# Cross-attention kernel: earlier mask preparation at start-up, and probability sums of the last group moved from GpSimd to VectorE with a reordered tail

A Trainium2 kernel in raw Bass, reviewed for correctness before it was run.

## The reference

~~~python
import numpy as np
import jax
import jax.numpy as jnp
def _softmax(x, axis=-1):
    return jax.nn.softmax(x, axis=axis)
def _gelu(x):
    return jax.nn.gelu(x, approximate=True)
def _silu(x):
    return jax.nn.silu(x)
def _sigmoid(x):
    return jax.nn.sigmoid(x)
def _layernorm(x, axis=-1, eps=1e-05):
    m = jnp.mean(x, axis=axis, keepdims=True)
    v = jnp.var(x, axis=axis, keepdims=True)
    return (x - m) / jnp.sqrt(v + eps)
def _scatter_add(tgt, idx, src, axis=0):
    return tgt.at[idx].add(src)
def _segment_sum(src, seg, n):
    return jax.ops.segment_sum(src, seg, n)
kernel_name = 'mk_xattn_seq_d1_seqx_r2_7c8501'
def setup_inputs(seed: int=0):
    np.random.seed(seed)
    _w = jnp.asarray
    def _rec_inputs():
        import jax
        import jax.numpy as jnp
        _rk = jax.random.key(seed)
        x = -0.0002928 + 1 * jax.random.normal(jax.random.fold_in(_rk, 1), (8, 512, 1024), jnp.float32)
        _lenS = 512 - jax.random.randint(jax.random.fold_in(_rk, 7), (8,), 0, max(1, 512 // 4) + 1, jnp.int32)
        _lenS2 = 512 - jax.random.randint(jax.random.fold_in(_rk, 8), (8,), 0, max(1, 512 // 4) + 1, jnp.int32)
        _ctx_2048P = jax.random.normal(jax.random.fold_in(_rk, 12), (8, 16, 1024), jnp.float32)
        _ctx_2048c = jax.random.dirichlet(jax.random.fold_in(_rk, 512), 0.3 * jnp.ones((16,), jnp.float32), (8, 512))
        _ctx_2048t = jnp.einsum('bsk,bkd->bsd', _ctx_2048c, _ctx_2048P)
        _ctx_2048t = _ctx_2048t * jax.lax.rsqrt(jnp.mean(jnp.square(_ctx_2048t)) + 1e-12) * 0.953939
        ctx_2048 = -1.39393e-06 + 0.999914 * (_ctx_2048t + 0.3 * jax.random.normal(jax.random.fold_in(_rk, 612), (8, 512, 1024), jnp.float32))
        _validS = jnp.arange(512)[None, :] < _lenS[:, None]
        _validS2 = jnp.arange(512)[None, :] < _lenS2[:, None]
        _causal = jnp.tril(jnp.ones((512, 512), dtype=bool))
        mask_Bx1x2048_bf1 = jnp.ones((8, 1, 1024), dtype=bool)
        return (x, ctx_2048, mask_Bx1x2048_bf1)
    x, ctx_2048, mask_Bx1x2048_bf1 = _rec_inputs()
    def _L0_xattn_setup():
        import jax, jax.numpy as jnp
        import numpy as np
        import math
        N_HEADS = 16
        EPS = 1e-05
        def _masked_instance_norm(x, mask):
            m = mask.astype(x.dtype)
            x = x * m
            n_valid = jnp.sum(m, axis=-1, keepdims=True)
            mean = jnp.sum(x, axis=-1, keepdims=True) / n_valid
            var = jnp.sum(x * x, axis=-1, keepdims=True) / n_valid - mean * mean
            x = (x - mean) / jnp.sqrt(jax.nn.relu(var) + EPS)
            return x * m
        key = jax.random.key(seed)
        ks = jax.random.split(key, 8)
        bs, c, t1, t2 = (2, 512, 1024, 1024)
        s = 1.0 / math.sqrt(c)
        return {'x': jax.random.normal(ks[0], (bs, c, t1), jnp.float32), 'mask': jnp.ones((bs, 1, t1), jnp.bool_), 'kv': jax.random.normal(ks[1], (bs, c, t2), jnp.float32), 'kv_mask': jnp.ones((bs, 1, t2), jnp.bool_), 'Wq': jax.random.normal(ks[2], (c, c), jnp.float32) * s, 'bq': jnp.zeros((c,), jnp.float32), 'Wk': jax.random.normal(ks[3], (c, c), jnp.float32) * s, 'bk': jnp.zeros((c,), jnp.float32), 'Wv': jax.random.normal(ks[4], (c, c), jnp.float32) * s, 'bv': jnp.zeros((c,), jnp.float32)}
    _L0_xattn_all = _L0_xattn_setup()
    _L0_xattn_in = {k: v for k, v in _L0_xattn_all.items() if k in ('Wq', 'bq', 'Wk', 'bk', 'Wv', 'bv')}
    del _L0_xattn_all
    return {'x': x, 'ctx_2048': ctx_2048, 'mask_Bx1x2048_bf1': mask_Bx1x2048_bf1, 'L0_xattn_Wq': _L0_xattn_in['Wq'], 'L0_xattn_bq': _L0_xattn_in['bq'], 'L0_xattn_Wk': _L0_xattn_in['Wk'], 'L0_xattn_bk': _L0_xattn_in['bk'], 'L0_xattn_Wv': _L0_xattn_in['Wv'], 'L0_xattn_bv': _L0_xattn_in['bv']}
def reference(x, ctx_2048, mask_Bx1x2048_bf1, L0_xattn_Wq, L0_xattn_bq, L0_xattn_Wk, L0_xattn_bk, L0_xattn_Wv, L0_xattn_bv):
    import jax
    import jax.numpy as jnp
    def _L0_xattn_ref(x, mask, kv, kv_mask, Wq, bq, Wk, bk, Wv, bv):
        import jax, jax.numpy as jnp
        import numpy as np
        import math
        N_HEADS = 16
        EPS = 1e-05
        def _masked_instance_norm(x, mask):
            m = mask.astype(x.dtype)
            x = x * m
            n_valid = jnp.sum(m, axis=-1, keepdims=True)
            mean = jnp.sum(x, axis=-1, keepdims=True) / n_valid
            var = jnp.sum(x * x, axis=-1, keepdims=True) / n_valid - mean * mean
            x = (x - mean) / jnp.sqrt(jax.nn.relu(var) + EPS)
            return x * m
        bs, c, t1 = x.shape
        h = N_HEADS
        d = c // h
        scale = 1.0 / math.sqrt(d)
        q = jnp.einsum('oc,bct->bot', Wq, x) + bq[None, :, None]
        k = jnp.einsum('oc,bct->bot', Wk, kv) + bk[None, :, None]
        v = jnp.einsum('oc,bct->bot', Wv, kv) + bv[None, :, None]
        q = q.reshape(bs, h, d, t1).transpose(0, 1, 3, 2)
        k = k.reshape(bs, h, d, -1)
        v = v.reshape(bs, h, d, -1).transpose(0, 1, 3, 2)
        attn = jnp.einsum('bhqd,bhdk->bhqk', q * scale, k)
        attn = jnp.where(kv_mask[:, :, None, :], attn, -jnp.inf)
        attn = jax.nn.softmax(attn, axis=-1)
        mean = jnp.einsum('bhqk,bhkd->bhqd', attn, v)
        ex2 = jnp.einsum('bhqk,bhkd->bhqd', attn, v * v)
        std = jnp.sqrt(jax.nn.relu(ex2 - mean * mean))
        mean = mean.transpose(0, 1, 3, 2).reshape(bs, c, t1)
        std = std.transpose(0, 1, 3, 2).reshape(bs, c, t1)
        xn = _masked_instance_norm(x, mask)
        out = (xn * std + mean) * mask.astype(x.dtype)
        return out
    x = _L0_xattn_ref(x, mask_Bx1x2048_bf1, ctx_2048, mask_Bx1x2048_bf1, L0_xattn_Wq, L0_xattn_bq, L0_xattn_Wk, L0_xattn_bk, L0_xattn_Wv, L0_xattn_bv)
    return x
_drawn_inputs = setup_inputs
def setup_inputs(seed=0):
    import zlib
    import numpy as np
    out = dict(_drawn_inputs(seed))
    spreads = {'L0_xattn_bq': (0.0, 0.281), 'L0_xattn_bk': (0.0, 0.8), 'L0_xattn_bv': (0.0, 0.1)}
    factors = {}
    for name, (base, spread) in spreads.items():
        noise = np.random.default_rng([zlib.crc32(name.encode()), seed]).standard_normal(out[name].shape)
        drawn = base * np.exp(spread * noise) if base else spread * noise
        out[name] = jnp.asarray(drawn.astype(out[name].dtype))
    for name, factor in factors.items():
        out[name] = (out[name] * factor).astype(out[name].dtype)
    return out
~~~

## The kernel before

This version passed the check below.

Parts that the change does not touch are left out, as marked.

~~~python
from contextlib import ExitStack
import concourse.bass as bass
from concourse import mybir
F32 = mybir.dt.float32
F32R = mybir.dt.float32r
U8 = mybir.dt.uint8
ALU = mybir.AluOpType
ACT = mybir.ActivationFunctionType
AX_X = mybir.AxisListType.X
P = 128
EPS = 1e-5
MASKED = 2.0 ** 127
def wait(eng, sem, value):
    if isinstance(value, int) and value <= 0:
        return
    eng.wait_ge(sem, value)
def settled_wait(eng, sem, value):
    wait(eng, sem, value)
    if not isinstance(value, int):
        eng.nop(nofuse=True)
class Maxima:
    HD = 32
    GH = P // HD
    QH = 512
    MASK_ROW, MAX_ROW, ROWS = 3 * HD, 3 * HD + 1, 3 * HD + 3
    MACROS = 8
    def __init__(self, nc, ctx, T, scratch):
        GH = self.GH
        self.KT = T // P
        self.scratch = scratch
        def sb(name, shape, dt):
            return ctx.enter_context(nc.sbuf_tensor(name, shape, dt))
        def psum(name, shape):
            return ctx.enter_context(nc.psum_tensor(name, shape, F32))
        def sem(name):
            return ctx.enter_context(nc.semaphore(name))
        self.q_sb = sb("q_sb", [P, GH, T], F32R)
        self.k_sb = sb("k_sb", [P, GH, T], F32R)
        self.negmax2 = sb("negmax2", [P, 2, 2, self.KT], F32)
        self.negmax = sb("negmax", [P, self.KT], F32)
        self.negmax_rows = sb("negmax_rows", [self.KT, 2, P], F32R)
        self.ones = sb("ones", [P, self.HD], F32)
        self.ident = sb("ident", [P, P], F32)
        self.qk_max = psum("qk_max", [P, 3, self.QH])
        self.pv = psum("pv", [P, 2, self.QH])
        self.ones_done = sem("ones_done")
        self.ident_in = sem("ident_in")
        self.qk_in = [sem(f"qk_in{i}") for i in range(GH)]
        self.maxrow_in = [sem(f"maxrow_in{i}") for i in range(GH)]
        self.max_ready = sem("max_ready")
        self.max_taken = sem("max_taken")
        self.negmax_done = sem("negmax_done")
        self.turned = sem("turned")
        self.rows_hi = sem("rows_hi")
        self.rows_done = sem("rows_done")
        self.score_ready = sem("score_ready")
        self.pv_taken = sem("pv_taken")
    def constants(self, pool):
        pool.memset(self.q_sb[self.MASK_ROW:self.ROWS, :, :].bitcast(F32), 1.0).then_inc(self.ones_done, 1)
        pool.wait_ge(self.ones_done, 1)
        pool.memset(self.k_sb[self.MASK_ROW:self.ROWS, :, :].bitcast(F32), 1.0).then_inc(self.ones_done, 1)
        pool.wait_ge(self.ones_done, 2)
        pool.memset(self.ones[:, :], 1.0).then_inc(self.ones_done, 1)
    def load_qk(self, sp, g, j):
        GH, HD = self.GH, self.HD
        q_hi, q_lo, k_hi, k_lo, v_t, mask_f, mask_b = self.scratch
        gg, s = g + j // GH, j % GH
        rows = bass.ds(gg * P + s * HD, HD)
        wait(sp, self.score_ready, 2 * self.MACROS * (4 * g + j - GH + 1))
        for part, (q_src, k_src) in enumerate(((q_hi, k_hi), (q_hi, k_lo), (q_lo, k_hi))):
            at = slice(part * HD, (part + 1) * HD)
            sp.dma_start(self.q_sb[at, s, :].bitcast(F32), q_src[rows, :]).then_inc(self.qk_in[s], 16)
            sp.dma_start(self.k_sb[at, s, :].bitcast(F32), k_src[rows, :]).then_inc(self.qk_in[s], 16)
        sp.dma_start(self.k_sb[self.MASK_ROW:self.MASK_ROW + 1, s, :].bitcast(F32),
                     mask_b[bass.ds(gg, 1), :]).then_inc(self.qk_in[s], 16)
    def load_maxrow(self, sp, g, j):
# ... lines 77 to 83 left out
    def max_tile(self, pe, g, j, n, half):
        s = j % self.GH
        if n == 0 and half == 0:
            pe.wait_ge(self.qk_in[s], 7 * 16 * (g + j // self.GH + 1))
        i = 2 * self.KT * s + 2 * n + half
        wait(pe, self.max_taken, TILES_PER_GROUP * (g + j // self.GH) + before_in_bank(i) + 1)
        cols = slice(half * self.QH, (half + 1) * self.QH)
        pe.matmul(self.qk_max[:, bank_of(i), :], self.q_sb[0:self.MAX_ROW, s, n * P:(n + 1) * P],
                  self.k_sb[0:self.MAX_ROW, s, cols], start=True, stop=True).then_inc(self.max_ready, 1)
    def turn(self, pe, g, j):
        pe.wait_ge(self.negmax_done, 4 * g + j + 1)
        wait(pe, self.pv_taken, 2 * (4 * g + j - 1))
        pe.transpose(self.pv[0:self.KT, 1, 0:P], self.negmax[:, :], self.ident[:, :]).then_inc(self.turned, 1)
    def take_max(self, dve, g, j, n, half):
        head = 4 * g + j
        dve.wait_ge(self.max_ready, 2 * self.KT * head + 2 * n + half + 1)
        if n == 0 and half == 0:
            wait(dve, self.negmax_done, head - 1)
        bank = bank_of(2 * self.KT * (j % self.GH) + 2 * n + half)
        dve.tensor_reduce(self.negmax2[:, j % 2, half, n:n + 1], self.qk_max[:, bank, :], AX_X, ALU.max, negate=True).then_inc(self.max_taken, 1)
    def join_max(self, dve, g, j):
        head = 4 * g + j
        settled_wait(dve, self.max_taken, 2 * self.KT * (head + 1))
        wait(dve, self.turned, head)
        dve.tensor_reduce(self.negmax[:, :], self.negmax2[:, j % 2, :, :].rearrange("p h n -> p n h"), AX_X,
# ... lines 109 to 121 left out
TILES_PER_GROUP = 64
# ... lines 123 to 129 left out
def project(nc, x, kv, mask, wqT, bq, wkT, bk, wvT, bv, ident_in, scratch, norm_ab, mx):
    B, C, T = x.shape
    CT = C // P
    TT = T // P
    HALF = 512
    NH = T // HALF
    HD = 32
    HEADS = C // HD
    BANKS = 3
    TILES = CT * NH
    TPB = 2 * TILES + TT
# ... lines 141 to 143 left out
    with ExitStack() as ctx:
        def sb(name, shape, dt):
            return ctx.enter_context(nc.sbuf_tensor(name, shape, dt))
        def sem(name):
            return ctx.enter_context(nc.semaphore(name))
# ... lines 149 to 174 left out
        ps = [ctx.enter_context(nc.psum_tensor(f"proj{i}", [P, HALF], F32)) for i in range(BANKS)]
# ... lines 176 to 204 left out
        def _(sp):
# ... lines 206 to 214 left out
            def channels(src, b, r):
                if isinstance(b, int):
                    return src[b, r * P:(r + 1) * P, :]
                return src[bass.ds(b, 1), r * P:(r + 1) * P, :].rearrange("a p t -> (a p) t")
            def load_mask(b):
                settled_wait(sp, mask_done, b)
                row = mask[b] if isinstance(b, int) else mask[bass.ds(b, 1)].rearrange("a o t -> (a o) t")
                sp.dma_start(mask_u8[:, :], row.broadcast_to([P, T])).then_inc(mask_in, 16)
            def store_masks(b):
# ... lines 224 to 229 left out
                sp.wait_ge(evac_done, TPB * b + TILES * n + 2 * o + 2)
                rows = bass.ds(b * C + o * P, P)
                hi, lo = ((q_hi, q_lo), (k_hi, k_lo))[n]
                sp.dma_start(hi[rows, :], out_hi[:, o % 2, :].bitcast(F32)).then_inc(stored[o % 2], 16)
                sp.dma_start(lo[rows, :], out_lo[:, o % 2, :].bitcast(F32)).then_inc(stored[o % 2], 16)
            def store_v(b, part):
                sp.wait_ge(evac_done, TPB * b + 2 * TILES + (part + 1) * TT // 2)
                tiles = slice(part * TT // 2, (part + 1) * TT // 2)
                for g in range(CT):
                    sp.dma_start(v_t[bass.ds(b * C + g * P, P), :].rearrange(
                                     "p (h t d) -> p h t d", h=4, d=HD)[:, :, tiles, :],
                                 v_sb[:, 4 * g:4 * g + 4, tiles, :]).then_inc(v_stored, 16)
            load_w(0, wqT)
            for r in range(CT):
                load_x(0, r)
            load_mask(0)
            sp.dma_start(bqk[:, 0, :], bq).then_inc(consts_in, 16)
            sp.dma_start(bqk[:, 1, :], bk).then_inc(consts_in, 16)
            sp.dma_start(bv_sb[:, :], bv.rearrange("(a o) -> a o", a=1).broadcast_to([P, C])).then_inc(consts_in, 16)
            load_w(1, wkT)
            load_w(2, wvT)
            sp.dma_start(mx.ident[:, :], ident_in).then_inc(mx.ident_in, 16)
            def body(b, first=False, last=False):
                if last:
                    for s in stored:
                        sp.wait_ge(s, 4 * 32)
                    sp.wait_ge(mask_stored, B * CT * 32)
                    mx.load_qk(sp, 0, 0)
                for o in range(CT):
# ... lines 259 to 261 left out
                    if first and o == 2:
                        store_masks(0)
                    if not last and o == 2:
                        load_mask(b + 1)
                    if not last and o == 3:
                        for r in range(CT):
                            load_x(b + 1, r)
# ... lines 269 to 271 left out
                for o in range(CT):
                    if not last and o == 3:
                        store_masks(b + 1)
                    store(b, 1, o)
                if last:
                    mx.load_maxrow(sp, 0, 0)
                else:
                    for r in range(CT):
                        load_kv(b + 1, r)
# ... lines 281 to 287 left out
        @block.gpsimd
        def _(pool):
            mx.constants(pool)
        @block.scalar
        def _(act):
# ... lines 293 to 295 left out
            def part_hi(b, first, r):
                wait(act, mm_done, TPB * b - TPB + TILES if first == 0 else TPB * b)
                act.wait_ge(raw_in[r], 32 * b + (16 if first == 0 else 32))
                act.activation(in_hi[:, first + r, :], raw[:, r, :], ACT.Copy).then_inc(hi_done, 1)
            def square(b, r):
# ... lines 301 to 341 left out
        def _(dve):
            def weight_lo(j):
                dve.wait_ge(w_hi_done, j + 1)
                dve.tensor_tensor(w_lo[:, j, :, :], w_raw[j], w_hi[:, j, :, :].bitcast(F32),
                                  ALU.subtract).then_inc(w_lo_done, 1)
            def take_mask(b):
                settled_wait(dve, mask_in, 16 * b + 16)
                settled_wait(dve, mask_stored, 32 * CT * b)
# ... lines 350 to 352 left out
                dve.tensor_scalar(mask_row, mask_sb[mx.MASK_ROW:mx.MASK_ROW + 1, :], MASKED, -MASKED, ALU.mult,
                                  ALU.add).then_inc(maskrow_done, 1)
                dve.tensor_reduce(nval[:, bass.ds(b, 1)], mask_sb[:, :], AX_X, ALU.add).then_inc(nval_done, 1)
            def part_lo(b, first, r):
                dve.wait_ge(hi_done, 8 * b + first + r + 1)
                wait(dve, mm_done, TPB * b - TPB + TILES if first == 0 else TPB * b)
                dve.tensor_tensor(in_lo[:, first + r, :], raw[:, r, :], in_hi[:, first + r, :].bitcast(F32),
                                  ALU.subtract).then_inc(lo_done, 1)
            def times_mask(b, r):
# ... lines 362 to 365 left out
                dve.tensor_tensor_reduce(xm[:, :], raw[:, r, :], mask_sb[:, :], 1.0, 0.0, ALU.mult,
                                         ALU.add, sum4[:, r:r + 1]).then_inc(xm_done, 1)
            def keep_sums(b):
                dve.wait_ge(xm_done, 4 * b + 4)
# ... lines 370 to 382 left out
            def evacuate_v(b, i):
# ... lines 384 to 386 left out
                dve.tensor_tensor(v_sb[:, :, i, :], ps[t % BANKS][:, :].rearrange("p (h d) -> p h d", d=HD),
                                  bv_sb[:, :].rearrange("p (h d) -> p h d", d=HD),
                                  ALU.add).then_inc(evac_done, 1)
            def norm():
                dve.wait_ge(stat_done, 2 * B)
# ... lines 392 to 403 left out
                dve.wait_ge(root, 1)
                dve.tensor_scalar(var[:, :], sqs[:, :], 0.0, EPS, ALU.max, ALU.add).then_inc(chain, 1)
                dve.wait_ge(root, 2)
                dve.reciprocal(norm_ab[:, 0, :], mean2[:, :]).then_inc(chain, 1)
# ... lines 408 to 411 left out
            def first_heads(t):
                if MAX0 <= t < MAX0 + mx.KT:
                    for half in range(2):
                        mx.take_max(dve, 0, 0, t - MAX0, half)
                if t == JOIN0:
                    mx.join_max(dve, 0, 0)
                if t == ROWS0:
                    for part in range(2):
                        mx.take_rows(dve, 0, 0, part)
                if MAX1 <= t < MAX1 + mx.KT:
                    for half in range(2):
                        mx.take_max(dve, 0, 1, t - MAX1, half)
            weight_lo(0)
            for r in range(CT):
                part_lo(0, 0, r)
            dve.wait_ge(consts_in, 48)
            dve.wait_ge(mx.ones_done, 3)
            take_mask(0)
            def body(b, first=False, last=False):
                for i in range(TILES):
                    evacuate_lo(b, 0, i)
                    if first and i < CT:
                        times_mask(0, i)
                    if first and i == CT - 1:
                        weight_lo(1)
                    if first and i >= CT:
                        part_lo(0, 4, i - CT)
                    if not first and i < CT:
                        part_lo(b, 4, i)
                    if last:
# ... lines 442 to 444 left out
                for i in range(TILES):
                    evacuate_lo(b, 1, i)
                    if first and i == 0:
                        weight_lo(2)
                    if not last and i < CT:
                        part_lo(b + 1, 0, i)
                    if not last and i == CT:
                        take_mask(b + 1)
                    if last:
                        first_heads(TILES + i)
                for i in range(TT):
                    evacuate_v(b, i)
                    if not last and i < CT:
                        times_mask(b + 1, i)
                    if not last and i == CT:
                        keep_sums(b + 1)
                    if last:
# ... lines 462 to 466 left out
        def _(pe):
            def products(b, t, pairs):
                wait(pe, evac_done, TPB * b + t - BANKS + 1)
                for n, (lhsT, rhs) in enumerate(pairs):
                    mm = pe.matmul(ps[t % BANKS][:, :], lhsT, rhs, start=(n == 0), stop=(n == len(pairs) - 1))
                mm.then_inc(mm_done, 1)
            def parts(a_hi, a_lo, b_hi, b_lo):
                return [(a_hi, b_hi), (a_hi, b_lo), (a_lo, b_hi)]
            def first_heads(t):
                if MAX0 <= t < MAX0 + mx.KT:
                    for half in range(2):
                        mx.max_tile(pe, 0, 0, t - MAX0, half)
                if t == TURN0:
                    pe.wait_ge(mx.ident_in, 16)
                    mx.turn(pe, 0, 0)
                if MAX1 <= t < MAX1 + mx.KT:
                    for half in range(2):
                        mx.max_tile(pe, 0, 1, t - MAX1, half)
            def body(b, first=False, last=False):
                for n in range(2):
                    if first:
                        pe.wait_ge(w_lo_done, n + 1)
                    pe.wait_ge(lo_done, 8 * b + 4 + 4 * n)
                    for i in range(TILES):
                        out = slice((i // NH) * P, (i // NH + 1) * P)
                        cols = slice((i % NH) * HALF, (i % NH + 1) * HALF)
                        pairs = []
# ... lines 494 to 511 left out
def attend(nc, x, out, scratch, sum_rows, recip_rows, norm_ab, mx):
    B, C, T = x.shape
    HD, GH, QH, MACROS, ROWS = mx.HD, mx.GH, mx.QH, mx.MACROS, mx.ROWS
    NG = B * C // P
    KT = T // P
    SCALE = float(HD) ** -0.5
# ... lines 518 to 521 left out
    with ExitStack() as ctx:
        def sb(name, shape, dt):
            return ctx.enter_context(nc.sbuf_tensor(name, shape, dt))
        def psum(name, shape):
            return ctx.enter_context(nc.psum_tensor(name, shape, F32))
        def sem(name):
            return ctx.enter_context(nc.semaphore(name))
        v_sb = sb("v_sb_", [P, GH, KT * HD], F32)
        vv_sb = sb("vv_sb", [P, GH, KT, 2 * HD], F32)
        probs = sb("probs", [P, 4, KT + 1, QH], F32)
        added = sb("added", [P, 2, GH, 2, QH], F32)
        pv_sb = sb("pv_sb", [P, 2, T], F32)
        mean_a = sb("mean_a", [P, T], F32)
# ... lines 535 to 550 left out
        score = psum("score", [P, 3, QH])
        q_sb, k_sb, qk_max, pv, ones = mx.q_sb, mx.k_sb, mx.qk_max, mx.pv, mx.ones
        max_taken, score_ready, pv_taken, maxrow_in = mx.max_taken, mx.score_ready, mx.pv_taken, mx.maxrow_in
        v_in = [sem(f"v_in{i}") for i in range(GH)]
        probs_ready = sem("probs_ready")
        vsq_ready = sem("vsq_ready")
        pv_done = sem("pv_done")
        first_added = sem("first_added")
        last_added = sem("last_added")
        all_added = sem("all_added")
        totalled = sem("totalled")
        regrouped = [sem(f"regrouped{i}") for i in range(2)]
        sums_ready = sem("sums_ready")
        sums_taken = sem("sums_taken")
        sums_stored = sem("sums_stored")
        sums_in = sem("sums_in")
        recip_done = sem("recip_done")
        recipm_done = sem("recipm_done")
        recip_stored = sem("recip_stored")
        recip_in = sem("recip_in")
        folded = sem("folded")
        scaled = sem("scaled")
        meansq_done = sem("meansq_done")
        var_done = sem("var_done")
        relu_done = sem("relu_done")
        std_done = sem("std_done")
        x_in = sem("x_in")
        ab_done = sem("ab_done")
        xn_done = sem("xn_done")
        prod_done = sem("prod_done")
        out_done = sem("out_done")
        out_stored = sem("out_stored")
        block = ctx.enter_context(nc.Block())
        LAST = NG - 1
        SUMS_AT = MACROS - 2
        SUM_TILE = [2 * KT * 2 + 2 * m for m in (SUMS_AT, SUMS_AT + 1)]
        SUM_BANK = [bank_of(i) for i in SUM_TILE]
        def over_groups(eng, body):
            for g in range(3):
                body(g)
            with eng.Fori(3, LAST) as g:
                body(g)
            body(LAST)
        def is_last(g):
            return isinstance(g, int) and g == LAST
        def exists(f):
            return not isinstance(f, int) or f >= 0
        def has_head(g, j):
            return not (is_last(g) and j >= GH)
        @block.sync
        def _(sp):
            def load_v(g, j):
                gg, s = g + j // GH, j % GH
                wait(sp, vsq_ready, 2 * (4 * g + j - GH + 1))
                sp.dma_start(v_sb[:, s, :], v_t[bass.ds(gg * P, P), s * KT * HD:(s + 1) * KT * HD]
                             ).then_inc(v_in[s], 16)
            def regroup(g, j):
# ... lines 608 to 633 left out
            def load_x(f):
                wait(sp, out_stored, 16 * f)
                sp.dma_start(x_sb[:, :], x_rows[bass.ds(f * P, P), :]).then_inc(x_in, 16)
            def store_out(f):
                sp.wait_ge(out_done, 2 * f + 2)
                sp.dma_start(out_rows[bass.ds(f * P, P), :], x_sb[:, :]).then_inc(out_stored, 16)
            for j in range(3):
                load_v(0, j)
            def body(g):
                for j in range(GH):
                    if has_head(g, j + 1):
                        mx.load_maxrow(sp, g, j + 1)
                    if has_head(g, j + 3):
                        mx.load_qk(sp, g, j + 3)
                        load_v(g, j + 3)
                    if j or exists(g - 1):
                        regroup(g if j else g - 1, j - 1 if j else GH - 1)
                    if j == 0 and exists(g - 1):
                        sums_to_queries(g - 1)
                    if j == 2 and exists(g - 1):
                        recip_to_channels(g - 1)
                    if j == 3 and exists(g - 2):
                        store_out(g - 2)
                    if j == 3 and exists(g - 1):
                        load_x(g - 1)
            over_groups(sp, body)
            regroup(LAST, GH - 1)
            sums_to_queries(LAST)
            recip_to_channels(LAST)
            store_out(LAST - 1)
            load_x(LAST)
            store_out(LAST)
            sp.wait_ge(out_stored, 16 * NG)
        @block.tensor
        def _(pe):
            def scores(g, j, m):
                if m == 0:
                    pe.wait_ge(maxrow_in[j], 32 * (g + 1))
                for n in range(2):
                    i = 2 * MACROS * j + 2 * m + n
                    wait(pe, probs_ready, TILES_PER_GROUP * g + before_in_bank(i) + 1)
                    kt = 2 * (m % 4) + n
                    pe.matmul(score[:, bank_of(i), :], k_sb[0:ROWS, j, kt * P:(kt + 1) * P],
                              q_sb[0:ROWS, j, (m // 4) * QH:(m // 4 + 1) * QH], start=True, stop=True
                              ).then_inc(score_ready, 1)
            def products(g, j, m):
# ... lines 680 to 682 left out
                    pe.wait_ge(vsq_ready, 2 * (head + 1))
                if m % 4 == 0:
                    wait(pe, pv_taken, 2 * head + half - 1)
                if m == 4 and has_head(g, j + 1):
                    pe.wait_ge(mx.rows_done, head + 2)
                for n in range(2):
                    kt = 2 * (m % 4) + n
                    mm = pe.matmul(pv[64 * n:64 * n + 64, half, :], vv_sb[:, j, kt, :],
                                   probs[:, (2 * j + half) % 4, kt, :], start=(m % 4 == 0), stop=(m % 4 == 3))
                mm.then_inc(pv_done, 1)
            def sums(f, half, maxima):
                if half == 0:
                    pe.wait_ge(totalled, 8 * f + 8)
                pe.wait_ge(max_taken, maxima)
                for h in range(GH):
                    mm = pe.matmul(qk_max[h * HD:(h + 1) * HD, SUM_BANK[half], :], ones[:, :],
                                   added[:, half, h, 0, :], start=True, stop=True)
                mm.then_inc(sums_ready, 1)
            def body(g):
                for j in range(GH):
                    for m in range(MACROS):
                        scores(g, j, m)
                        with_sums = j == 0 and m >= SUMS_AT and exists(g - 1)
                        if with_sums:
                            sums(g - 1, m - SUMS_AT, TILES_PER_GROUP * g + before_in_bank(SUM_TILE[m - SUMS_AT]) + 1)
                        elif has_head(g, j + 2):
                            mx.max_tile(pe, g, j + 2, m, 0)
                        if m:
                            products(g, j, m - 1)
                        elif j:
                            products(g, j - 1, MACROS - 1)
                        elif exists(g - 1):
                            products(g - 1, GH - 1, MACROS - 1)
                        if m == 2 and has_head(g, j + 1):
                            mx.turn(pe, g, j + 1)
                        if with_sums:
                            pe.wait_ge(sums_taken, 2 * g - 1 + m - SUMS_AT)
                            mx.max_tile(pe, g, j + 2, m, 0)
                        if has_head(g, j + 2):
# ... lines 722 to 727 left out
        def _(act):
            def square_v(g, j):
                s = j % GH
                act.wait_ge(v_in[s], 16 * (g + j // GH + 1))
                wait(act, pv_done, MACROS * (4 * g + j - GH + 1))
                v = v_sb[:, s, :].rearrange("p (k d) -> p k d", d=HD)
                act.activation(vv_sb[:, s, :, 0:HD], v, ACT.Copy).then_inc(vsq_ready, 1)
# ... lines 735 to 745 left out
            def take_pv(g, j, half):
                head = 4 * g + j
                act.wait_ge(pv_done, MACROS * head + 4 * half + 4)
                if half == 0:
                    wait(act, regrouped[j % 2], 64 * (2 * g + j // 2))
# ... lines 751 to 768 left out
            def body(g):
                for j in range(GH):
                    for m in range(MACROS):
                        exp(g, j, m)
                        if m == 1 and j:
                            take_pv(g, j - 1, 1)
                        if m == 1 and not j and exists(g - 1):
                            take_pv(g - 1, GH - 1, 1)
                        if m == 5:
                            take_pv(g, j, 0)
                        if m == 6 and has_head(g, j + 1):
                            square_v(g, j + 1)
                        if j == 0 and m == SUMS_AT and exists(g - 2):
                            root(g - 2)
                        if j == 0 and m == 0 and exists(g - 2):
                            mean_squared(g - 2)
                        if j == 0 and m == 4 and exists(g - 2):
                            normalise(g - 2)
                        if j == 0 and m == 5 and exists(g - 2):
                            relu(g - 2)
            over_groups(act, body)
            take_pv(LAST, GH - 1, 1)
            mean_squared(LAST - 1)
            normalise(LAST - 1)
            relu(LAST - 1)
            root(LAST - 1)
            mean_squared(LAST)
            normalise(LAST)
            relu(LAST)
            root(LAST)
        @block.vector
        def _(dve):
            def add_first(g, j, half, n):
                unit = 8 * g + 2 * j + half
                dve.wait_ge(pv_done, 4 * unit + 2)
                exps = probs[:, (2 * j + half) % 4, :, n * QH // 4:(n + 1) * QH // 4]
                dve.tensor_reduce(exps[:, KT, :], exps[:, 0:3, :].rearrange("p k q -> p q k"), AX_X,
                                  ALU.add).then_inc(first_added, 1)
            def take_sums(f, half):
                cols = slice(half * QH, (half + 1) * QH)
                dve.wait_ge(sums_ready, 2 * f + half + 1)
                wait(dve, sums_stored, 16 * f)
                dve.tensor_copy(sum_sb[:, cols], qk_max[:, SUM_BANK[half], :]).then_inc(sums_taken, 1)
            def invert(f):
                settled_wait(dve, sums_in, 32 * (f + 1))
                wait(dve, recipm_done, f)
                dve.reciprocal(recip_c[:, :, :], sum_c[:, :, :]).then_inc(recip_done, 1)
                settled_wait(dve, recip_done, f + 1)
                wait(dve, recip_stored, 16 * f)
                dve.tensor_tensor(recip_m[:, :, :], recip_c[:, :, :],
                                  mask_c[:, :].rearrange("p (a e) -> p a e", a=1).broadcast_to([P, GH, T // P]),
# ... lines 820 to 829 left out
            def plus_mean(f, half):
                cols = slice(half * QH, (half + 1) * QH)
                dve.wait_ge(prod_done, 2 * f + half + 1)
                dve.tensor_tensor(x_sb[:, cols], x_sb[:, cols], mean[:, cols], ALU.add).then_inc(out_done, 1)
            def body(g):
                for j in range(GH):
                    for m in range(MACROS):
                        for half in range(2):
                            if j == 0 and m >= SUMS_AT and half == 0 and exists(g - 1):
                                take_sums(g - 1, m - SUMS_AT)
                            if has_head(g, j + 1) and m == 0 and half == 1:
                                mx.join_max(dve, g, j + 1)
                            if has_head(g, j + 2):
                                mx.take_max(dve, g, j + 2, m, half)
                            if has_head(g, j + 1) and m == 2:
                                mx.take_rows(dve, g, j + 1, half)
                        if m >= 2 and m < 6:
                            add_first(g, j, 0, m - 2)
                        if m >= 6:
                            add_first(g, j, 1, m - 6)
                        if m < 2 and (j or exists(g - 1)):
                            add_first(g if j else g - 1, (j - 1) % GH, 1, m + 2)
                        if j == 1 and m in (3, 6) and exists(g - 2):
                            times_std(g - 2, m // 6)
                        if j == 2 and m == 1 and exists(g - 1):
                            invert(g - 1)
                            take_ab(g - 1)
                        if j == 2 and m in (4, 7) and exists(g - 2):
                            plus_mean(g - 2, m // 7)
            over_groups(dve, body)
            for n in range(2, 4):
                add_first(LAST, GH - 1, 1, n)
            for half in range(2):
                times_std(LAST - 1, half)
            for half in range(2):
                plus_mean(LAST - 1, half)
            for half in range(2):
                take_sums(LAST, half)
            invert(LAST)
            take_ab(LAST)
            for half in range(2):
                times_std(LAST, half)
                plus_mean(LAST, half)
        @block.gpsimd
        def _(pool):
            def add_last(g, j, half):
                unit = 8 * g + 2 * j + half
                pool.wait_ge(pv_done, 4 * unit + 4)
                exps = probs[:, (2 * j + half) % 4, :, :]
                pool.tensor_tensor(exps[:, 3:5, :], exps[:, 3:5, :], exps[:, 5:7, :], ALU.add).then_inc(last_added, 1)
                pool.wait_ge(last_added, unit + 1)
                pool.wait_ge(first_added, 4 * unit + 4)
                if j == 0:
                    wait(pool, sums_ready, 2 * g)
                pool.tensor_tensor(added[:, half, j, :, :], exps[:, 3:5, :], exps[:, KT - 1:KT + 1, :],
                                   ALU.add).then_inc(all_added, 1)
                pool.wait_ge(all_added, unit + 1)
                pool.tensor_tensor(added[:, half, j, 0, :], added[:, half, j, 0, :], added[:, half, j, 1, :],
                                   ALU.add).then_inc(totalled, 1)
            def fold(f):
                for s in regrouped:
                    pool.wait_ge(s, 128 * (f + 1))
                wait(pool, scaled, 2 * f)
                pool.tensor_tensor(mean_raw[:, :], mean_a[:, :], mean_b[:, :], ALU.add).then_inc(folded, 1)
                pool.tensor_tensor(sq_raw[:, :], sq_a[:, :], sq_b[:, :], ALU.add).then_inc(folded, 1)
            def divide(f):
                pool.wait_ge(recip_in, 64 * (f + 1))
                pool.wait_ge(folded, 2 * (f + 1))
                wait(pool, out_done, 2 * f)
                pool.tensor_tensor(mean[:, :], mean_raw[:, :], recip[:, :], ALU.mult).then_inc(scaled, 1)
                pool.tensor_tensor(sq[:, :], sq_raw[:, :], recip[:, :], ALU.mult).then_inc(scaled, 1)
            def variance(f):
                pool.wait_ge(meansq_done, f + 1)
                pool.tensor_tensor(sq[:, :], sq[:, :], std[:, :], ALU.subtract).then_inc(var_done, 1)
            def body(g):
                for j in range(GH):
                    if j:
                        add_last(g, j - 1, 1)
                    elif exists(g - 1):
                        add_last(g - 1, GH - 1, 1)
                    if j == 0 and exists(g - 2):
                        variance(g - 2)
                    if j == 0 and exists(g - 1):
                        fold(g - 1)
                    if j == 3 and exists(g - 1):
                        divide(g - 1)
                    add_last(g, j, 0)
            over_groups(pool, body)
            add_last(LAST, GH - 1, 1)
            variance(LAST - 1)
            fold(LAST)
            divide(LAST)
            variance(LAST)
def cross_attention(nc, x, kv, mask, wqT, bq, wkT, bk, wvT, bv, ident_in, out):
    B, C, T = x.shape
    groups = B * C // P
    def dram(name, shape):
        return nc.dram_tensor(name, shape, F32, kind="Internal").ap()
    scratch = [dram(n, (B * C, T)) for n in ("q_hi", "q_lo", "k_hi", "k_lo", "v_rows")]
    scratch += [dram(n, (groups, T)) for n in ("mask_rows", "mask_bias_rows")]
    sum_rows = dram("sum_rows", (groups * 4, T))
    recip_rows = dram("recip_rows", (groups * 4, T))
    with ExitStack() as ctx:
        norm_ab = ctx.enter_context(nc.sbuf_tensor("norm_ab", [P, 2, groups], F32))
# ... lines 934 to 936 left out
def kernel(x, ctx_2048, mask_Bx1x2048_bf1, L0_xattn_Wq, L0_xattn_bq, L0_xattn_Wk, L0_xattn_bk, L0_xattn_Wv,
# ... lines 938 to 954 left out
    args = [nc.dram_tensor(n, a.shape, mybir.dt.from_np(a.dtype), kind="ExternalInput").ap()
            for n, a in arrays.items()]
    out = nc.dram_tensor("out", arrays["x"].shape, F32, kind="ExternalOutput").ap()
# ... lines 958 to 960 left out
~~~

## The change

The change shortens both ends of the kernel. At the start, the mask row is loaded first, and VectorE builds the mask as soon as the `k_sb` constant rows are set, while GpSimd goes on filling `q_sb` and `ones`. At the end, VectorE takes over the softmax-denominator additions of the last two heads of the last group (`add_late`, with three semaphores of its own), and the tail collects sums and stores earlier. ScalarE's `relu` and `root` move one macro step later so that they stall less on variance.

~~~diff
--- before.py
+++ after.py
@@ -55,11 +55,11 @@
         self.rows_done = sem("rows_done")
         self.score_ready = sem("score_ready")
         self.pv_taken = sem("pv_taken")
     def constants(self, pool):
+        pool.memset(self.k_sb[self.MASK_ROW:self.ROWS, :, :].bitcast(F32), 1.0).then_inc(self.ones_done, 1)
+        pool.wait_ge(self.ones_done, 1)
         pool.memset(self.q_sb[self.MASK_ROW:self.ROWS, :, :].bitcast(F32), 1.0).then_inc(self.ones_done, 1)
-        pool.wait_ge(self.ones_done, 1)
-        pool.memset(self.k_sb[self.MASK_ROW:self.ROWS, :, :].bitcast(F32), 1.0).then_inc(self.ones_done, 1)
         pool.wait_ge(self.ones_done, 2)
         pool.memset(self.ones[:, :], 1.0).then_inc(self.ones_done, 1)
     def load_qk(self, sp, g, j):
         GH, HD = self.GH, self.HD
@@ -238,12 +238,12 @@
                 for g in range(CT):
                     sp.dma_start(v_t[bass.ds(b * C + g * P, P), :].rearrange(
                                      "p (h t d) -> p h t d", h=4, d=HD)[:, :, tiles, :],
                                  v_sb[:, 4 * g:4 * g + 4, tiles, :]).then_inc(v_stored, 16)
+            load_mask(0)
             load_w(0, wqT)
             for r in range(CT):
                 load_x(0, r)
-            load_mask(0)
             sp.dma_start(bqk[:, 0, :], bq).then_inc(consts_in, 16)
             sp.dma_start(bqk[:, 1, :], bk).then_inc(consts_in, 16)
             sp.dma_start(bv_sb[:, :], bv.rearrange("(a o) -> a o", a=1).broadcast_to([P, C])).then_inc(consts_in, 16)
             load_w(1, wkT)
@@ -420,14 +420,14 @@
                         mx.take_rows(dve, 0, 0, part)
                 if MAX1 <= t < MAX1 + mx.KT:
                     for half in range(2):
                         mx.take_max(dve, 0, 1, t - MAX1, half)
+            dve.wait_ge(mx.ones_done, 1)
+            take_mask(0)
             weight_lo(0)
             for r in range(CT):
                 part_lo(0, 0, r)
             dve.wait_ge(consts_in, 48)
-            dve.wait_ge(mx.ones_done, 3)
-            take_mask(0)
             def body(b, first=False, last=False):
                 for i in range(TILES):
                     evacuate_lo(b, 0, i)
                     if first and i < CT:
@@ -477,8 +477,9 @@
                     for half in range(2):
                         mx.max_tile(pe, 0, 0, t - MAX0, half)
                 if t == TURN0:
                     pe.wait_ge(mx.ident_in, 16)
+                    pe.wait_ge(mx.ones_done, 3)
                     mx.turn(pe, 0, 0)
                 if MAX1 <= t < MAX1 + mx.KT:
                     for half in range(2):
                         mx.max_tile(pe, 0, 1, t - MAX1, half)
@@ -559,8 +560,11 @@
         last_added = sem("last_added")
         all_added = sem("all_added")
         totalled = sem("totalled")
         regrouped = [sem(f"regrouped{i}") for i in range(2)]
+        late_last = sem("late_last")
+        late_all = sem("late_all")
+        late_total = sem("late_total")
         sums_ready = sem("sums_ready")
         sums_taken = sem("sums_taken")
         sums_stored = sem("sums_stored")
         sums_in = sem("sums_in")
@@ -584,8 +588,9 @@
         LAST = NG - 1
         SUMS_AT = MACROS - 2
         SUM_TILE = [2 * KT * 2 + 2 * m for m in (SUMS_AT, SUMS_AT + 1)]
         SUM_BANK = [bank_of(i) for i in SUM_TILE]
+        LATE = 2
         def over_groups(eng, body):
             for g in range(3):
                 body(g)
             with eng.Fori(3, LAST) as g:
@@ -658,10 +663,10 @@
                         load_x(g - 1)
             over_groups(sp, body)
             regroup(LAST, GH - 1)
             sums_to_queries(LAST)
+            store_out(LAST - 1)
             recip_to_channels(LAST)
-            store_out(LAST - 1)
             load_x(LAST)
             store_out(LAST)
             sp.wait_ge(out_stored, 16 * NG)
         @block.tensor
@@ -691,9 +696,11 @@
                                    probs[:, (2 * j + half) % 4, kt, :], start=(m % 4 == 0), stop=(m % 4 == 3))
                 mm.then_inc(pv_done, 1)
             def sums(f, half, maxima):
                 if half == 0:
-                    pe.wait_ge(totalled, 8 * f + 8)
+                    late = 2 * (GH - LATE) if is_last(f) else 0
+                    pe.wait_ge(totalled, 8 * f + 8 - late)
+                    wait(pe, late_total, late)
                 pe.wait_ge(max_taken, maxima)
                 for h in range(GH):
                     mm = pe.matmul(qk_max[h * HD:(h + 1) * HD, SUM_BANK[half], :], ones[:, :],
                                    added[:, half, h, 0, :], start=True, stop=True)
@@ -777,15 +784,15 @@
                         if m == 5:
                             take_pv(g, j, 0)
                         if m == 6 and has_head(g, j + 1):
                             square_v(g, j + 1)
-                        if j == 0 and m == SUMS_AT and exists(g - 2):
+                        if j == 0 and m == 7 and exists(g - 2):
                             root(g - 2)
                         if j == 0 and m == 0 and exists(g - 2):
                             mean_squared(g - 2)
                         if j == 0 and m == 4 and exists(g - 2):
                             normalise(g - 2)
-                        if j == 0 and m == 5 and exists(g - 2):
+                        if j == 0 and m == 6 and exists(g - 2):
                             relu(g - 2)
             over_groups(act, body)
             take_pv(LAST, GH - 1, 1)
             mean_squared(LAST - 1)
@@ -803,8 +810,20 @@
                 dve.wait_ge(pv_done, 4 * unit + 2)
                 exps = probs[:, (2 * j + half) % 4, :, n * QH // 4:(n + 1) * QH // 4]
                 dve.tensor_reduce(exps[:, KT, :], exps[:, 0:3, :].rearrange("p k q -> p q k"), AX_X,
                                   ALU.add).then_inc(first_added, 1)
+            def add_late(j, half):
+                done = 2 * (j - LATE) + half
+                dve.wait_ge(pv_done, 4 * (8 * LAST + 2 * j + half) + 4)
+                exps = probs[:, (2 * j + half) % 4, :, :]
+                dve.tensor_tensor(exps[:, 3:5, :], exps[:, 3:5, :], exps[:, 5:7, :], ALU.add).then_inc(late_last, 1)
+                dve.wait_ge(late_last, done + 1)
+                dve.wait_ge(first_added, 4 * (8 * LAST + 2 * j + half) + 4)
+                dve.tensor_tensor(added[:, half, j, :, :], exps[:, 3:5, :], exps[:, KT - 1:KT + 1, :],
+                                  ALU.add).then_inc(late_all, 1)
+                dve.wait_ge(late_all, done + 1)
+                dve.tensor_tensor(added[:, half, j, 0, :], added[:, half, j, 0, :], added[:, half, j, 1, :],
+                                  ALU.add).then_inc(late_total, 1)
             def take_sums(f, half):
                 cols = slice(half * QH, (half + 1) * QH)
                 dve.wait_ge(sums_ready, 2 * f + half + 1)
                 wait(dve, sums_stored, 16 * f)
@@ -848,8 +867,12 @@
                         if m >= 6:
                             add_first(g, j, 1, m - 6)
                         if m < 2 and (j or exists(g - 1)):
                             add_first(g if j else g - 1, (j - 1) % GH, 1, m + 2)
+                        if is_last(g) and j >= LATE and m == 5:
+                            add_late(j, 0)
+                        if is_last(g) and j > LATE and m == 1:
+                            add_late(j - 1, 1)
                         if j == 1 and m in (3, 6) and exists(g - 2):
                             times_std(g - 2, m // 6)
                         if j == 2 and m == 1 and exists(g - 1):
                             invert(g - 1)
@@ -858,14 +881,15 @@
                             plus_mean(g - 2, m // 7)
             over_groups(dve, body)
             for n in range(2, 4):
                 add_first(LAST, GH - 1, 1, n)
+            add_late(GH - 1, 1)
+            for half in range(2):
+                take_sums(LAST, half)
             for half in range(2):
                 times_std(LAST - 1, half)
             for half in range(2):
                 plus_mean(LAST - 1, half)
-            for half in range(2):
-                take_sums(LAST, half)
             invert(LAST)
             take_ab(LAST)
             for half in range(2):
                 times_std(LAST, half)
@@ -902,21 +926,22 @@
                 pool.wait_ge(meansq_done, f + 1)
                 pool.tensor_tensor(sq[:, :], sq[:, :], std[:, :], ALU.subtract).then_inc(var_done, 1)
             def body(g):
                 for j in range(GH):
-                    if j:
+                    late = is_last(g) and j >= LATE
+                    if j == 0 and exists(g - 1):
+                        add_last(g - 1, GH - 1, 1)
+                    if j and not (late and j > LATE):
                         add_last(g, j - 1, 1)
-                    elif exists(g - 1):
-                        add_last(g - 1, GH - 1, 1)
                     if j == 0 and exists(g - 2):
                         variance(g - 2)
                     if j == 0 and exists(g - 1):
                         fold(g - 1)
                     if j == 3 and exists(g - 1):
                         divide(g - 1)
-                    add_last(g, j, 0)
+                    if not late:
+                        add_last(g, j, 0)
             over_groups(pool, body)
-            add_last(LAST, GH - 1, 1)
             variance(LAST - 1)
             fold(LAST)
             divide(LAST)
             variance(LAST)
~~~

## The check

The check is the build for the chip, then a run in the instruction-level simulator with its race detector on. The run must end, and the outputs must be finite and agree with the reference within bounds. The ways it can end:

A. it passes
B. a data race: two accesses to the same memory (SBUF, PSUM or DRAM) that nothing orders, a PSUM bank conflict among them
C. a semaphore race: a wait that different increments can meet, or an increment or clear that is not ordered with a wait and can change what the wait sees
D. deadlock or hang: instructions wait on each other for ever, whether the build finds the cycle, the simulator stops, or the run times out
E. NaN or inf turns up in an output or on the way
F. wrong values: finite, but they differ from the reference by more than the check allows
G. a read of memory that was never written or still holds another tile's data, or an access out of bounds
H. the build refuses the kernel: no space, an operand or instruction that the hardware rules do not allow, or a check of the builder such as low-precision accumulation
I. the chip stops the program with an error

## The review, before the run

**Start-up constants (least trust).** `constants` now fills `k_sb` rows 96–98 (`ones_done` 1), then `q_sb` rows 96–98 (2), then `ones` (3). Previously `dve.wait_ge(mx.ones_done, 3)` stood before `body`. Every later VectorE increment, including `evac_done`, therefore carried all three memsets to TensorE and SP. Now VectorE waits only for 1, which covers the `k_sb` memset alone.

The readers of the `q_sb` rows need checking.
- `max_tile` reads `self.q_sb[0:self.MAX_ROW, s, ...]`. `MAX_ROW` is 97, so the read includes partition 96, which only the GpSimd memset writes. `load_qk` fills partitions 0–95 of `q_sb`, and the mask DMA goes to `k_sb`.
- Before `max_tile(pe, 0, 0, ...)` TensorE waits on `qk_in` (SP DMAs), `max_taken` (no wait for the first tiles, then VectorE), and `evac_done`/`lo_done` (VectorE). None of these carries `ones_done` 2 any longer. The shown SP code never waits on `ones_done`, and GpSimd has no other instruction in this block.
- The new `pe.wait_ge(mx.ones_done, 3)` sits under `t == TURN0`. `turn` waits for `negmax_done` 1, which comes from `join_max` after `max_taken` reaches 16. So all 16 `max_tile` matmuls of head 0 must be issued before that wait.

The `q_sb` memset and head 0's maximum matmuls are thus a write and a read of partition 96 with no ordering path. In time the memset ends long before, so the values would be right. A happens-before detector still sees an unordered pair. VectorE's wait is for 1 and covers the `k_sb` memset alone, so it cannot pick up the second increment by chance. A hidden wait could save it, but the old version needed none.

**Other start-up orders.**
- `k_sb` row 96: the memset precedes `take_mask` through `ones_done` 1, then the mask store, then `load_qk`. This is safe if the hidden `mask_row` is a `k_sb` row, which the reorder suggests.
- `load_maxrow` writes `q_sb` rows 97–98 only after `turned`, hence after the TURN0 wait. `sums` reads `ones` after that wait too.
- `load_mask(0)` first: `mask_done` 0 is no wait and nothing circular appears.

**Late sums, counts with LAST = 31.**
- GpSimd in the last group keeps units (0,0), (0,1), (1,0), (1,1). `totalled` ends at 248 + 4 = 252, and `sums` waits for 8·31 + 8 − 4 = 252.
- VectorE runs `add_late` for (2,0), (2,1), (3,0), (3,1), so `done` is 0 to 3 and `late_total` ends at 4, as awaited.
- `first_added` is complete at each call: unit half 0 at `m == 5`, half 1 at `m == 1` of the next head or in the tail.
- `probs` has four unit slots. Units of heads 2 and 3 follow heads 0 and 1, which GpSimd still counts in `all_added`, so ScalarE's hidden wait should not starve.
- `added` for heads 2 and 3 was last read by `sums(30, ...)`. VectorE passes `sums_ready` 62 in `take_sums` at `j == 0`, before its first late write.
- Same-engine dependences are held by `late_last`, `late_all` and the wait on `first_added`. Separate semaphores avoid two engines incrementing one.

**Tail order.** VectorE runs `take_sums(LAST)`, `times_std(30)`, `plus_mean(30)`, then `invert(LAST)`. SP runs `sums_to_queries(LAST)`, `store_out(30)`, then `recip_to_channels(LAST)`. The orders agree and no cycle appears. GpSimd's `variance(30)` follows ScalarE's `mean_squared(30)` as before.

**ScalarE.** `relu` at 6 and `root` at 7 keep their relative order. `times_std` first needs `root` at `j == 1`, `m == 3`.

**Numerics and rules.** The additions are the same in fp32 and the same order. Three semaphores and no new buffers are added. VectorE operands in `add_late` start at partition 0.

Chances: A 0.13, B 0.78, C 0.02, D 0.03, E 0.01, F 0.01, G 0.01, H 0.01, I 0.00.

Forecast: B

## The result

The version failed with a data race.

~~~text
RaceCondition: Single-core race (core 0)
READ(q_sb) without proper synchronization with prior op WRITE(q_sb) which is Pool instruction #6, but this READ is only synchronized with Pool instructions through #5.
Prior Instruction I-422 :  PL Memset wait:S[ones_done]>=1 out=[dt.float32@q_sb_set+393216:[[4096, 3], [1, 4096]]] mode=Const constant=1065353216  update:S[ones_done]++1
Current Instruction I-2016 :  PE Matmult wait:S[qk_in0]>=112 out=[dt.float32@qk_max_set:[[1536, 128], [1, 512]]] in=[dt.float32r@k_sb_set:[[4096, 97], [1, 512]], dt.float32r@q_sb_set:[[4096, 97], [1, 128]]] start_tensor_calc=True stop_tensor_calc=True tile_size=(128, 128) tile_position=(0, 0)  update:S[max_ready]++1
~~~

## The repair

A later version passed the same check. Against the failing version:

~~~diff
--- before.py
+++ after.py
@@ -467,24 +467,25 @@
         def _(pe):
             def products(b, t, pairs):
                 wait(pe, evac_done, TPB * b + t - BANKS + 1)
                 for n, (lhsT, rhs) in enumerate(pairs):
                     mm = pe.matmul(ps[t % BANKS][:, :], lhsT, rhs, start=(n == 0), stop=(n == len(pairs) - 1))
                 mm.then_inc(mm_done, 1)
             def parts(a_hi, a_lo, b_hi, b_lo):
                 return [(a_hi, b_hi), (a_hi, b_lo), (a_lo, b_hi)]
             def first_heads(t):
+                if t == MAX0:
+                    pe.wait_ge(mx.ones_done, 3)
                 if MAX0 <= t < MAX0 + mx.KT:
                     for half in range(2):
                         mx.max_tile(pe, 0, 0, t - MAX0, half)
                 if t == TURN0:
                     pe.wait_ge(mx.ident_in, 16)
-                    pe.wait_ge(mx.ones_done, 3)
                     mx.turn(pe, 0, 0)
                 if MAX1 <= t < MAX1 + mx.KT:
                     for half in range(2):
                         mx.max_tile(pe, 0, 1, t - MAX1, half)
             def body(b, first=False, last=False):
                 for n in range(2):
                     if first:
                         pe.wait_ge(w_lo_done, n + 1)
                     pe.wait_ge(lo_done, 8 * b + 4 + 4 * n)
~~~

## Which parts matter

Each of these was run through the same check:

- only the part of the repair at lines 476 to 476 (from `if MAX0 <= t < MAX0 + mx.KT:`) of the failing version: passed the check
- only the part of the repair at lines 481 to 481 (from `pe.wait_ge(mx.ones_done, 3)`) of the failing version: failed with a data race, as before

## Why

**The fault.** `constants` now fills rows `MASK_ROW:ROWS` (96 to 98) of `k_sb` first, of `q_sb` second and `ones` third, each adding 1 to `ones_done`. In the same change VectorE's `dve.wait_ge(mx.ones_done, 3)` became `dve.wait_ge(mx.ones_done, 1)`. TensorE's own wait for 3 was put at `if t == TURN0:`.

**Why it worked before.** The wait for 3 came before VectorE's `body`. Every later `evac_done` therefore followed all three memsets. TensorE's `wait(pe, evac_done, ...)` in `products`, and SP's `sp.wait_ge(evac_done, ...)` before its stores, carried that order on without a wait of their own. No line near `max_tile` showed that it depended on this.

**What is left after the change.** A wait for 1 is met by the `k_sb` memset alone. The paths from VectorE to TensorE now carry only that memset. GpSimd has only `mx.constants(pool)` in this block, so only `ones_done` signals there that the `q_sb` memset has ended.

**The message.** The prior write starts at element 393216 with a row of 4096 elements. 393216 / 4096 = 96, and it covers 3 partitions, so it is the `q_sb` memset; its wait `S[ones_done]>=1` fits its second place in `constants`.

The current instruction waits for `S[qk_in0]>=112`. `max_tile` emits `7 * 16 * (g + j // self.GH + 1)` only for `n == 0 and half == 0`. With g = 0 and j = 0 that is 112, so this is head 0's first maximum tile. Its `q_sb` operand has 97 partitions, which is `0:self.MAX_ROW`, so it includes partition 96. `load_qk` writes only partitions 0 to 95 of `q_sb`; the value in partition 96 comes from the memset alone.

The read is ordered with Pool "only" through #5, while the write is #6. That fits a TensorE that knows of the first memset through VectorE and of nothing later. That #5 is the `k_sb` memset is inferred; the message does not name it.

**Why the wait at TURN0 did not help.** `turn` waits for `negmax_done` to reach 1. That comes from `join_max`, which waits for `max_taken` to reach 2 · 8 · 1 = 16. All 16 maximum matmuls of head 0 therefore stand before the turn in TensorE's stream, and a wait placed after them orders none of them.

**The repair.** `if t == MAX0: pe.wait_ge(mx.ones_done, 3)` puts the wait ahead of the first `max_tile(pe, 0, 0, ...)`. The run with only this part passed, so it is sufficient. It is a cure: TensorE really waits until the `q_sb` and `ones` memsets have ended. Every later `q_sb` read on TensorE, and the read of `ones` in `sums`, follows it in the same stream.

Dropping the old wait at TURN0 is tidying. Alone it failed with a data race as before, and the version that kept that line beside the new wait passed.

The rest of the change has no part in this failure. The repaired version keeps `add_late`, its three semaphores, the reordered tail, the early `load_mask(0)` and the ScalarE shift, and it passed.

**Not settled.** A wait for 2 at the same place would order the reported pair, but would no longer cover `ones` by itself (not run). Restoring VectorE's wait for 3 before its `body` should also restore the old path (not run).

## On a chip

Probably no harm in practice: the memset is the second of GpSimd's three in this block, while the matmul comes during the last batch's projections, after the store and reload of head 0's q and k rows, so the values would very likely be right, though no run shows that timing. Nothing guarantees it, since the Trainium skill's architecture page says engines synchronise only through semaphores and calls unsynchronised concurrent access to the same memory a real hazard; a late memset would leave wrong contents in the row of `q_sb` that multiplies the mask row.

## The review in hindsight

The review forecast B and named the very pair the tool reported: the `q_sb` memset and head 0's maximum matmuls, meeting in partition 96.

The deciding step was to ask what the old `dve.wait_ge(mx.ones_done, 3)` had ordered for other engines, rather than only for VectorE. It noted that `evac_done` had "carried all three memsets to TensorE and SP" and that the new wait "covers the `k_sb` memset alone". It then compared the operand `self.q_sb[0:self.MAX_ROW, s, ...]` with the partitions that `load_qk` fills, which left the memset as the only writer of row 96.

It also did not accept the new wait because it was there. By counting 16 maximum tiles before `negmax_done` can reach 1, it showed that the wait at `TURN0` comes after the reads it would have to protect.

The areas it cleared, the late sums and the tail order among them, are unchanged in the version that passed.

## What to carry to other kernels

When a wait is lowered or moved, list every engine that relied on it through later semaphores, since a wait on one engine can order a third engine's reads without any line there saying so. For each constant row filled once at start-up, find, on each engine that reads it, the first instruction whose operand slice includes it, and check that a wait or a chain of semaphores orders the fill ahead of that one. A replacement wait orders nothing that stands before it in its own engine's stream, so check that no read of the buffer stands there.
